# A change to a kernel

A Trainium2 kernel in raw Bass. Each change is traced through the code before it is run; then its result is given, and at the end why.

## The inputs

From the reference program:

~~~python
kernel_name = 'mk_gnn_ffn_d2_gnn_r16_7f3113'
~~~

The reference program's inputs, by name, type and shape:

~~~text
x: float32 [6250, 256]
src: int32 [106250]
dst: int32 [106250]
edge_attr_64: float32 [106250, 64]
L0_gnn_Wq: float32 [256, 256]
L0_gnn_bq: float32 [256]
L0_gnn_Wk: float32 [256, 256]
L0_gnn_bk: float32 [256]
L0_gnn_Wv: float32 [256, 256]
L0_gnn_bv: float32 [256]
L0_gnn_Wskip: float32 [256, 256]
L0_gnn_bskip: float32 [256]
L0_gnn_Wgate: float32 [1, 768]
L0_gnn_bgate: float32 [1]
L0_gnn_ln_w: float32 [256]
L0_gnn_ln_b: float32 [256]
L0_gnn_prelu_a: float32 []
L0_ffn_W_gat: float32 [256, 16]
L0_ffn_att_src: float32 [4, 4]
L0_ffn_att_dst: float32 [4, 4]
L0_ffn_b_gat: float32 [16]
L0_ffn_ln_gamma: float32 [16]
L0_ffn_ln_beta: float32 [16]
L0_ffn_W1: float32 [4, 256, 512]
L0_ffn_b1: float32 [4, 512]
L0_ffn_W2: float32 [4, 512, 256]
L0_ffn_b2: float32 [4, 256]
L0_ffn_edge_index: int32 [2, 65536]
L1_gnn_W: float32 [256, 256]
L1_gnn_W_e: float32 [64, 256]
L1_gnn_att_src: float32 [8, 32]
L1_gnn_att_dst: float32 [8, 32]
L1_gnn_att_edge: float32 [8, 32]
L1_gnn_bias: float32 [256]
L1_gnn_gamma: float32 [256]
L1_gnn_beta: float32 [256]
L1_ffn_Wr: float32 [256, 8]
L1_ffn_br: float32 [8]
L1_ffn_W1: float32 [8, 256, 256]
L1_ffn_b1: float32 [8, 256]
L1_ffn_g1: float32 [8, 256]
L1_ffn_be1: float32 [8, 256]
L1_ffn_m1: float32 [8, 256]
L1_ffn_v1: float32 [8, 256]
L1_ffn_W2: float32 [8, 256, 256]
L1_ffn_b2: float32 [8, 256]
L1_ffn_g2: float32 [8, 256]
L1_ffn_be2: float32 [8, 256]
L1_ffn_m2: float32 [8, 256]
L1_ffn_v2: float32 [8, 256]
L1_ffn_Wo: float32 [8, 256, 256]
L1_ffn_bo: float32 [8, 256]
~~~

## The kernel

This version passes the check below. Parts that the changes do not touch are left out, as marked.

~~~python
from contextlib import ExitStack
import numpy as np
import concourse.bass as bass
from concourse import mybir
F32 = mybir.dt.float32
BF16 = mybir.dt.bfloat16
I32 = mybir.dt.int32
ALU = mybir.AluOpType
ACT = mybir.ActivationFunctionType
AX = mybir.AxisListType.X
P = 128
N = 6250
D = 256
NODE_TILES = -(-N // P)
# ... lines 15 to 17 left out
ROWS = TPC * P
# ... lines 19 to 24 left out
U = 4
# ... lines 26 to 31 left out
        self.pairs = -(-self.edge_tiles // 2)
        self.tiles = 2 * self.pairs
# ... lines 34 to 40 left out
GRAPH = EdgeList("g", 106250)
HOP = EdgeList("f", HOPS + NP)
R = 16
ROUNDS = GRAPH.steps // R
RS = R // 2
assert ROUNDS * R == GRAPH.steps and ROUNDS == 58 and GRAPH.stops == GRAPH.real_stops
MASK = P + (P + 1) + P + P
EARLY = P + (P + 1)
class Tally:
    def __init__(self, eng, sem):
        self.eng, self.sem = eng, sem
        self.before, self.per, self.turn, self.here = 0, 0, 0, 0
    def loop(self, turn, per):
        self.before += self.here
        self.turn, self.per, self.here = turn, per, 0
# ... lines 56 to 58 left out
        self.turn, self.per, self.here = 0, 0, 0
# ... lines 60 to 68 left out
        for sem in self.sems:
            self.nc.gpsimd.sem_clear(sem)
            self.nc.release_semaphore(sem)
    def sb(self, name, shape, dt=F32):
        return self.ctx.enter_context(self.nc.sbuf_tensor(f"{self.name}_{name}", shape, dt))
# ... lines 74 to 77 left out
    def sem(self, name):
        self.sems.append(self.nc.alloc_semaphore(f"{self.name}_{name}"))
        return self.sems[-1]
# ... lines 81 to 109 left out
            dve.tensor_scalar(K["minus_col"][:, :], K["pcol"][:, :], -1.0, None, ALU.mult)
# ... lines 111 to 126 left out
def stage_sort(nc, T, K, places):
# ... lines 128 to 130 left out
    NT = NODE_TILES
# ... lines 132 to 158 left out
        loaded = s.sem("loaded")
# ... lines 160 to 311 left out
        self.early = 16 * 16
        self.pair = held("pair", [P, HOP_TILES, 2])
class Scatter:
    B = 8
    def __init__(self, s, places, first, last, loops=False, placed=None):
        self.places, self.loops, self.placed = places, loops, placed
        self.first, self.turns = first, (last - first) // (2 * self.B)
        assert self.turns * 2 * self.B == last - first
        self.pos = s.sb("scatter_pos", [P, 2, self.B], I32)
        self.pair = s.sb("scatter_pair", [P, 2, self.B, 2], I32)
        self.staged = s.sem("scatter_staged")
        self.put = [s.gather_sem("put0"), s.gather_sem("put1")]
    def pool(self, pool, T):
        of, B = self.places, self.B
        loops = NODE_TILES if self.loops else 0
        for c in range(loops):
            pool.indirect_dma_start(out=T["f_pairs"], out_offset=bass.IndirectOffsetOnAxis(ap=of.loop_pos[:, c:c + 1], axis=0),
                                    in_=of.loop_pair[:, c, :], in_offset=None).then_inc(self.put[0], 16)
        with pool.Fori(0, self.turns) as i:
            for h in range(2):
                at = self.first + (2 * i + h) * B
# ... lines 333 to 336 left out
                pool.tensor_copy(self.pos[:, h, :], of.pos[:, bass.ds(at, B)]).then_inc(self.staged, 1)
                pool.wait_ge(self.staged, 2 * i + h + 1)
                pool.nop(nofuse=True)
                for u in range(B):
                    pool.indirect_dma_start(out=T["f_pairs"],
                                            out_offset=bass.IndirectOffsetOnAxis(ap=self.pos[:, h, u:u + 1], axis=0),
                                            in_=self.pair[:, h, u, :], in_offset=None).then_inc(self.put[h], 16)
        for h in range(2):
            pool.wait_ge(self.put[h], 16 * (B * self.turns + loops * (1 - h)))
def stage_split(nc, T, K):
    n = HOP.edge_tiles
    with ExitStack() as ctx:
        s = Scope(nc, ctx, "p")
        pairs = s.sb("pairs", [P, n, 2], I32)
        ends = s.sb("ends", [P, 2, n], I32)
        loaded = s.sem("loaded")
# ... lines 353 to 356 left out
        def _(sp):
            sp.dma_start(pairs[:, :, :], T["f_pairs"].rearrange("(p n) c -> p n c", p=P)).then_inc(loaded, 16)
# ... lines 359 to 363 left out
        def _(dve):
            dve.wait_ge(loaded, 16)
            for k in range(2):
                dve.tensor_copy(ends[:, k, :], pairs[:, :, k]).then_inc(split, 1)
def stage_schedule(nc, T, K, L):
    B, W = L.blocks, L.blocks * P
    with ExitStack() as ctx:
        s = Scope(nc, ctx, "m" + L.name)
        last_i = s.sb("last_i", [P, L.pair_blocks], I32)
        last = s.sb("last", [P, L.pair_blocks])
# ... lines 374 to 387 left out
        i_row = s.sb("i_row", [1, W])
        j_row = s.sb("j_row", [1, W // 2])
# ... lines 390 to 399 left out
        loaded = s.sem("loaded")
# ... lines 401 to 428 left out
        def _(sp):
            sp.wait_ge(filled, 1)
            with nc.allow_non_contiguous_dma(reason="one destination of each pair of tiles"):
                sp.dma_start(last_i[:, 0:full // P], pair_rows[0:full, 2 * P - 1:2 * P].rearrange("(b p) a -> p (b a)", p=P)
                             ).then_inc(loaded, 16)
                sp.dma_start(last_i[0:rest, full // P:full // P + 1], pair_rows[full:L.pairs, 2 * P - 1:2 * P]).then_inc(loaded, 16)
# ... lines 435 to 437 left out
            sp.dma_start(T[L.name + "_i_row"].rearrange("(a s) -> a s", a=1), i_row_i[:, :]).then_inc(stored, 16)
            sp.dma_start(T[L.name + "_j_row"].rearrange("(a s) -> a s", a=1), j_row_i[:, :]).then_inc(stored, 16)
# ... lines 440 to 491 left out
        def _(pe):
# ... lines 493 to 503 left out
            for k in range(2):
                for b in range(B):
                    of = val[:, 0, b, :] if k == 0 else rel[:, b, :]
# ... lines 507 to 510 left out
class Norm:
    def __init__(self, s, turn=True):
# ... lines 513 to 546 left out
    def scalar(self, act, K, c):
        act.wait_ge(self.var_ready, c + 1)
        act.activation(self.sd[:, :], self.mv[:, :, 1], ACT.Sqrt, bias=K["eps"][:, 0:1]).then_inc(self.sd_ready, 1)
# ... lines 550 to 563 left out
def stage_l0_project(nc, T, K, places):
    with ExitStack() as ctx:
# ... lines 566 to 569 left out
        bias = s.sb("bias", [P, 4 * D])
        out = s.sb("out", [P, 2 * TPC, 4 * D])
        pq = s.ps("pq", [P, 2, 2 * 512])
        loaded = s.sem("loaded")
# ... lines 574 to 582 left out
        def _(sp):
            sp.sem_inc(stored, 64)
            n.load(sp, T["x0"], 0)
            for k, m in enumerate(names):
                sp.dma_start(w[:, k, :, :], T["L0_gnn_W" + m].rearrange("(a p) f -> p a f", p=P)).then_inc(loaded, 16)
                sp.dma_start(bias[:, k * D:(k + 1) * D], bcast_rows(T["L0_gnn_b" + m], P)).then_inc(loaded, 16)
# ... lines 589 to 604 left out
        def _(dve):
# ... lines 606 to 610 left out
            def add_bias(c, tiles):
                for t in tiles:
                    dve.wait_ge(projected, TPC * c + t + 1)
                    to = out[:, bass.ds(c % 2 * TPC + t, 1), :].rearrange("p a w -> p (a w)")
                    dve.tensor_tensor(to, pq[:, t % 2, :], bias[:, :], ALU.add).then_inc(biased, 1)
# ... lines 616 to 657 left out
def stage_dot(nc, T, K, L, score):
    H = 4
    STOPS = DEPTH * U // 2
    with ExitStack() as ctx:
# ... lines 662 to 664 left out
        i_row = s.sb("i_row", [1, L.stops], I32)
        spread = s.sb("spread", [P, DEPTH, U * P])
# ... lines 667 to 672 left out
        loaded = s.sem("loaded")
        spread_in = [s.sem(f"spread_in{h}") for h in range(DEPTH)]
# ... lines 675 to 682 left out
        rel_flat = T[L.name + "_rel_rows"].rearrange("s e -> (s e)")
        @block.sync
        def _(sp):
            sp.dma_start(src[:, :], T[L.name + "_src_t"]).then_inc(loaded, 16)
            sp.dma_start(i_row[:, :], T[L.name + "_i_row"][0:L.stops].rearrange("(a s) -> a s", a=1)).then_inc(loaded, 16)
            sp.dma_start(keys[:, :, :], rows_of(T["l0_k"])).then_inc(loaded, 16)
            with sp.Fori(0, L.turns) as i:
                for h in range(DEPTH):
                    g = i * DEPTH + h
                    sp.wait_ge(apart_ready, g + 1)
                    sp.dma_start(spread[:, h, :], rel_flat[bass.ds(g * U * P, U * P)].partition_broadcast(P)
                                 ).then_inc(spread_in[h], 16)
# ... lines 695 to 707 left out
        def _(act):
            act.sem_inc(apart_ready, DEPTH)
            act.sem_inc(hot_ready, DEPTH)
            with act.Fori(0, L.turns) as i:
                for h in range(DEPTH):
                    g = i * DEPTH + h
                    act.wait_ge(spread_in[h], 16 * (i + 1))
                    act.activation(apart[:, h, :], spread[:, h, :], ACT.Abs, bias=K["minus_col"][:, 0:1]).then_inc(apart_ready, 1)
                    act.wait_ge(apart_ready, DEPTH + g + 1)
                    act.wait_ge(keys_out, g + 1)
                    act.activation(hot[:, h, :], apart[:, h, :], ACT.Relu, scale=-1.0, bias=K["ones"][:, 0:1]).then_inc(hot_ready, 1)
# ... lines 719 to 749 left out
def stage_softmax(nc, T, K, L, H, scale, score, places=None):
    B, S = L.blocks, L.steps
    W = B * P
    with ExitStack() as ctx:
# ... lines 754 to 775 left out
        loaded = s.sem("loaded")
# ... lines 777 to 794 left out
        def _(sp):
            for to, of in ((key, "_key_rows"), (rel, "_rel_rows")):
                sp.dma_start(to[:, :, :], T[L.name + of].rearrange("(b s) e -> s b e", s=P)).then_inc(loaded, 16)
# ... lines 798 to 904 left out
        def _(pe):
# ... lines 906 to 924 left out
            for b in range(B):
                for k in range(2):
                    at = (b * 2 + k) * H
# ... lines 928 to 937 left out
def stage_sum(nc, T, K, L, H, W, weight, acc, table):
# ... lines 939 to 942 left out
    with ExitStack() as ctx:
        s = Scope(nc, ctx, "a" + L.name + str(H))
        rel = s.sb("rel", [P, L.steps])
        i_row = s.sb("i_row", [1, L.stops], I32)
# ... lines 947 to 950 left out
        loaded = s.sem("loaded")
# ... lines 952 to 965 left out
        def _(sp):
            sp.dma_start(src[:, :], T[L.name + "_src_t"]).then_inc(loaded, 16)
            sp.dma_start(i_row[:, :], T[L.name + "_i_row"][0:L.stops].rearrange("(a s) -> a s", a=1)).then_inc(loaded, 16)
# ... lines 969 to 998 left out
        def _(dve):
            def weigh(i, h):
                g = i * DEPTH + h
                dve.wait_ge(got_in[h], 16 * U * (i + 1))
                dve.tensor_copy(idx[:, h, :], src[:, bass.ds((g + DEPTH) % (LAST + 1) * U, U)]).then_inc(idx_ready, 1)
                dve.wait_ge(summed, g + 1)
                w = weight[:, bass.ds(g * U, U), :]
                dve.tensor_copy(rhs[:, h, :, W:W + H], w)
                dve.tensor_tensor(rhs[:, h, :, 0:W].rearrange("p u (h c) -> p u h c", h=H),
                                  got[:, h, :, :].rearrange("p u (h c) -> p u h c", h=H),
                                  w.unsqueeze(3).broadcast_to((P, U, H, C)), ALU.mult).then_inc(rhs_ready, 1)
            def tiles_of(i):
                return nc.values_load_multi_w_load_instructions(i_row[0:1, bass.ds(i * STOPS, STOPS)],
                                                                engines=[mybir.EngineType.DVE],
                                                                min_val=0, max_val=NODE_TILES - 1)[1]
# ... lines 1014 to 1056 left out
def over_tiles(ap, tiles=TPC):
# ... lines 1058 to 1063 left out
class EdgeScores:
    L, H, A = GRAPH, 8, 64
    TILES = 8
# ... lines 1067 to 1069 left out
    FULL = GRAPH.edges // (TILES * P)
    assert HALVES * TILES == GRAPH.tiles and FULL == HALVES - 1 and (CHUNKS - 1) * PER < HALVES <= CHUNKS * PER and PER % RING == 0
    def __init__(self, s):
        A, H = self.A, self.H
# ... lines 1074 to 1099 left out
        A, H = self.A, self.H
# ... lines 1101 to 1106 left out
    def load(self, act, T, n, slot):
        rows, to = T["edge_attr_64"], self.attr[:, slot, :, :]
# ... lines 1109 to 1112 left out
        at = self.FULL * self.TILES * P
        whole, odd = divmod(self.L.edges - at, P)
        act.dma_start(to[0:odd, whole, :], rows[at + whole * P:self.L.edges, :]).then_inc(self.odd_in, 16)
        act.wait_ge(self.odd_in, 16)
        act.dma_start(to[:, 0:whole, :], rows[at:at + whole * P, :].rearrange("(u p) a -> p u a", p=P)).then_inc(self.attr_in[slot], 16)
# ... lines 1118 to 1135 left out
    def score(self, pe, n, m):
        pe.wait_ge(self.attr_t_ready, 2 + n + 1)
        pe.wait_ge(self.edge_ready, n + 1)
        w = 2 * self.H
        for k in range(self.TILES // 2):
            mm = pe.matmul(self.p_edge[:, m % 2, k * w:(k + 1) * w], self.attr_t[:, m % 2, k, :], self.ve[:, :], start=True, stop=True)
        mm.then_inc(self.edge_out, 1)
def stage_l0_finish(nc, T, K, sums, places):
    H, W = 4, D
    E = EdgeScores
    with ExitStack() as ctx:
# ... lines 1147 to 1165 left out
        loaded = [s.sem("loaded0"), s.sem("loaded1")]
# ... lines 1167 to 1206 left out
        def _(dve):
# ... lines 1208 to 1212 left out
            def finish(c, h, turn):
                skip, x0, out = slot(skips, c), slot(x0s, c), slot(outs, c)
# ... lines 1215 to 1247 left out
        def _(act):
            def gates(c):
                act.wait_ge(z_ready, c + 1)
                act.activation(gate[:, :], z[:, :], ACT.Sigmoid, bias=g_bias[:, 0:1]).then_inc(gate_ready, 1)
# ... lines 1252 to 1281 left out
def stage_hop_project(nc, T, K):
    H, E = 4, 4
    W = H * E
    with ExitStack() as ctx:
# ... lines 1286 to 1289 left out
        row = s.sb("row", [P, TPC, W + H])
# ... lines 1291 to 1293 left out
        loaded = s.sem("loaded")
# ... lines 1295 to 1300 left out
        def _(sp):
# ... lines 1302 to 1305 left out
            with sp.Fori(0, CHUNKS) as c:
# ... lines 1307 to 1309 left out
                sp.dma_start(chunk_of(T["f_table"], c), row[:, :, :]).then_inc(stored, 16)
# ... lines 1311 to 1358 left out
def stage_masks(nc, T, K, L):
    B, W = L.blocks, L.blocks * P
    with ExitStack() as ctx:
# ... lines 1362 to 1366 left out
        mask = s.sb("mask", [P, B, MASK])
        ends = s.sb("ends", [ROUNDS, 1 + 2 * R])
        link = s.sb("link", [ROUNDS, 2 * R])
        loaded = s.sem("loaded")
# ... lines 1371 to 1377 left out
        def _(sp):
            for to, of in ((key, "_key_rows"), (rel, "_rel_rows")):
                sp.dma_start(to[:, :, :], T[L.name + of].rearrange("(b s) e -> s b e", s=P)).then_inc(loaded, 16)
            sp.wait_ge(filled, 1)
            with nc.allow_non_contiguous_dma(reason="the first and last destination of each step"):
                for k, at in enumerate((0, P - 1)):
                    sp.dma_start(ends[:, 1 + k:1 + 2 * R:2],
                                 key_rows[0:ROUNDS * R, at:at + 1].rearrange("(p r) a -> p (r a)", r=R)).then_inc(ends_in, 16)
                sp.dma_start(ends[1:ROUNDS, 0:1], key_rows[0:(ROUNDS - 1) * R, P - 1:P].rearrange("(p r) a -> p (r a)", r=R)[:, R - 1:R]
# ... lines 1387 to 1389 left out
            sp.dma_start(T[L.name + "_masks"].rearrange("(b s) e -> s b e", s=P), mask[:, :, :]).then_inc(stored, 16)
            sp.wait_ge(stored, 32)
        @block.vector
        def _(dve):
# ... lines 1394 to 1402 left out
            for k, at in enumerate((0, P - 1)):
                to = mask[:, :, EARLY + k * P:EARLY + (k + 1) * P]
                ins = dve.tensor_tensor(to, key[:, :, :], key[:, :, at:at + 1].broadcast_to((P, B, P)), ALU.not_equal)
            dlink.done(ins)
            dve.tensor_scalar(mask[:, :, P + 1:2 * P], mask[:, :, P + 1:2 * P], -BIG, None, ALU.mult)
            dve.tensor_scalar(mask[:, :, EARLY:MASK], mask[:, :, EARLY:MASK], -BIG, None, ALU.mult).then_inc(ready, 1)
# ... lines 1409 to 1411 left out
def stage_l1_edges(nc, T, K, acc):
    L, H, C = GRAPH, 8, 32
    V = C + 1
    WV = H * V
    ROW = WV + H
    NT = NODE_TILES
    B4 = R // U
    SUMS = 4
    assert 3 * RS % SUMS == 0
    with ExitStack() as ctx:
        s = Scope(nc, ctx, "w")
# ... lines 1423 to 1438 stand in the diff
        rel0 = s.sb("rel0", [H, ROUNDS])
        lane_i = s.sb("lane_i", [P, 2], I32)
        lane = s.sb("lane", [P, 2])
# ... lines 1442 to 1458 left out
        of = s.sb("of", [H, 2 * R + 2])
# ... lines 1460 to 1466 left out
        pd = s.ps("pd", [P, 512])
# ... lines 1468 to 1470 left out
        p_one, p_chain, p_tops = px[:, 0:P], px[0:H, P:P + 2 * R], px[:, 2 * P:2 * P + 2 * R]
        p_weight, p_fade = pwf[:, 0:P], pwf[:, P:P + H]
        loaded = s.sem("loaded")
# ... lines 1474 to 1480 stand in the diff
        got_in = [s.gather_sem(f"got_in{k}") for k in range(3)]
        idx_ready = s.sem("idx_ready")
        apart_ready = s.sem("apart_ready")
        spread_apart = s.sem("spread_apart")
        hot_t_ready = s.sem("hot_t_ready")
        expanded = s.sem("expanded")
        dst_taken = s.sem("dst_taken")
        based = s.sem("based")
        one_ready = s.sem("one_ready")
# ... lines 1490 to 1496 stand in the diff
        fade_ready = s.sem("fade_ready")
        fade_mat_ready = s.sem("fade_mat_ready")
        fade_out = s.sem("fade_out")
# ... lines 1500 to 1502 left out
        weights_out = s.sem("weights_out")
        rhs_ready = s.sem("rhs_ready")
        hot_ready = s.sem("hot_ready")
        summed = s.sem("summed")
        added = s.sem("added")
        block = ctx.enter_context(nc.Block())
# ... lines 1509 to 1539 stand in the diff
                sp.dma_start(rel0[:, :], T[L.name + "_rel_rows"][0:L.steps, 0:1].rearrange("(p r) a -> p (r a)", r=R)[:, 0]
# ... lines 1541 to 1561 stand in the diff
            pool.iota(cols_i[:, :], pattern=[[1, P]], base=0, channel_multiplier=0).then_inc(iotas, 1)
            def gather(p, k, free):
                pool.wait_ge(idx_ready, p + 1)
                for b in range(B4):
                    if free:
                        pool.wait_ge(summed, RS * (p - 3) + 2 * b + 2)
# ... lines 1568 to 1577 left out
            gather(ROUNDS - 1, (ROUNDS - 1) % 3, True)
        @block.scalar
        def _(act):
            def make_hot(p, k, b):
                n = p * B4 + b
                if not isinstance(p, int) or n >= 3:
                    act.wait_ge(summed, 2 * n - 4)
                act.activation(hot[:, (k * B4 + b) % 3, :, :], apart[:, k, b * U:(b + 1) * U, :], ACT.Relu, scale=-1.0,
                               bias=K["ones"][:, 0:1]).then_inc(hot_ready, 1)
            def make_apart(p, k, b):
# ... lines 1588 to 1610 stand in the diff
                hot_t_of(0)
                hot_of(-1, 1)
                hot_t_of(1)
                apart_of(0)
                hot_of(-1, 2)
                hot_t_of(2)
                if now_:
                    act.wait_ge(drop_ready, p + 1)
                    act.activation(fade[:, :], drop[:, :], ACT.Exp).then_inc(fade_ready, 1)
                apart_of(1)
                hot_t_of(3)
                hot_of(-1, 3)
                apart_of(2)
# ... lines 1624 to 1641 stand in the diff
            link.done(dve.memset(links[:, :, :], -BIG))
# ... lines 1643 to 1649 stand in the diff
            link.done(split_in_three(dve, link, to_dst[:, :, :], [parts[:, :, k, :] for k in range(3)]))
            dve.sem_inc(parts_ready, 1)
            dve.wait_ge(iotas, 2)
            dve.tensor_scalar(lane_i[:, 0:1], lane_i[:, 0:1], H.bit_length() - 1, None, ALU.arith_shift_right)
            dve.tensor_scalar(lane_i[:, 1:2], lane_i[:, 1:2], H - 1, None, ALU.bitwise_and)
            link.done(dve.tensor_scalar(cols_i[:, :], cols_i[:, :], H - 1, None, ALU.bitwise_and))
            dve.tensor_copy(cols[:, :], cols_i[:, :])
            link.done(dve.tensor_copy(lane[:, :], lane_i[:, :]))
# ... lines 1658 to 1665 stand in the diff
                if isinstance(p, int) and p == 0:
                    dve.wait_ge(edge_in, 16)
                for n in range(RS):
                    ins = dve.tensor_tensor(base[:, 2 * n:2 * n + 2, :], got[:, k, 2 * n:2 * n + 2, WV:ROW],
                                            edge[:, bass.ds(pair[n] * 2, 2), :], ALU.add)
                dve.wait_ge(expanded, B4 * (p + 1))
                dve.tensor_reduce(from_dst[:, :, :], pd[:, 0:R * 3 * H].rearrange("p (r k h) -> p r h k", k=3, h=H), AX, ALU.add
                                  ).then_inc(dst_taken, 1)
                dve.wait_ge(dst_taken, p + 1)
                dve.tensor_tensor(base[:, :, :], base[:, :, :], from_dst[:, :, :], ALU.add).then_inc(based, 1)
                dve.wait_ge(based, p + 1)
                flat = base[:, :, :].rearrange("p r h -> p (r h)")
                dve.scalar_tensor_tensor(one[:, :], flat, 0.2, flat, ALU.mult, ALU.max).then_inc(one_ready, 1)
            def spans(p):
                dve.wait_ge(early_in, 16 * (p + 1))
                dve.wait_ge(one_turned, p + 1)
                link.done(dve.tensor_tensor(now[:, :], p_one, early[:, 0:P], ALU.add))
                dve.tensor_tensor_scan(seg[:, :], early[:, P:2 * P], now[:, :], -BIG, ALU.add, ALU.max)
                link.done(dve.tensor_tensor_scan(bwd[:, ::-1], early[:, P + 1:2 * P + 1][:, ::-1], now[:, ::-1], -BIG, ALU.add, ALU.max))
                dve.tensor_scalar(ends[:, :, 0], diag[:, :], bwd[:, 0:1], None, ALU.mult)
                dve.tensor_scalar(ends[:, :, 1], diag[:, :], seg[:, P - 1:P], None, ALU.mult).then_inc(ends_ready, 1)
                dve.tensor_tensor(tops[:, :], seg[:, :], bwd[:, :], ALU.max).then_inc(early_free, 1)
            def chains(p):
                dve.tensor_copy(of[:, :], links[:, bass.ds(p, 1), :].rearrange("h a n -> h (a n)"))
                dve.wait_ge(chained, p + 1)
                link.done(dve.tensor_copy(chain[:, 1:2 * R + 1], p_chain))
                dve.tensor_tensor_scan(c_left[:, :], of[:, 0:2 * R + 1], chain[:, :], -BIG, ALU.add, ALU.max)
                link.done(dve.tensor_tensor_scan(c_right[:, ::-1], of[:, 1:2 * R + 2][:, ::-1], chain[:, ::-1], -BIG, ALU.add, ALU.max))
# ... lines 1694 to 1699 left out
            def differences(p):
# ... lines 1701 to 1704 left out
                link.done(dve.tensor_tensor(picked[:, :, :], p_tops.rearrange("p (r k) -> p r k", k=2),
                                            diag[:, :].unsqueeze(2).broadcast_to((P, R, 2)), ALU.mult))
                link.done(dve.tensor_reduce(mine[:, :], picked[:, :, :].rearrange("p r k -> p k r"), AX, ALU.add))
                dve.wait_ge(late_in, 16 * (p + 1))
# ... lines 1709 to 1715 stand in the diff
                w = p_weight[:, b * U * H:(b + 1) * U * H].rearrange("p (u h) -> p u h", h=H)
                dve.tensor_tensor(rows, rows, w.unsqueeze(3).broadcast_to((P, U, H, V)), ALU.mult).then_inc(rhs_ready, 1)
            def add(p, k, n, tile):
                g = p * RS + n
                dve.wait_ge(summed, g + 1)
                dve.wait_ge(added, p * (RS + 1) + n + 1)
                to = acc[:, bass.ds(tile, 1), :].rearrange("p a w -> p (a w)")
# ... lines 1723 to 1746 stand in the diff
                    weigh(p - 1, one_back, 1)
                    add(p - 1, one_back, 0, tile[2])
                    add(p - 1, one_back, 1, tile[3])
                if now_:
                    chains(p)
                if behind:
# ... lines 1753 to 1766 stand in the diff
            round_(1, 1, 0, True, True, False)
            done = link.here
            round_(2, 2, 0, True, True, True)
            done = link.here - done
            with dve.Fori(0, 17) as i:
                link.loop(i, 3 * done)
                for k in range(3):
                    round_(3 * i + 3 + k, k, i + 1, True, True, True)
            link.leave(17)
            for p in range(54, ROUNDS):
                round_(p, p % 3, p // 3, True, True, True)
            round_(ROUNDS, ROUNDS % 3, 0, False, True, True)
            round_(ROUNDS + 1, (ROUNDS + 1) % 3, 0, False, False, True)
        @block.tensor
        def _(pe):
            pe.wait_ge(parts_ready, 1)
            def expand(p, b, tile):
                pe.wait_ge(hot_t_ready, p * B4 + b + 1)
                if b == 0 and not (isinstance(p, int) and p == 0):
# ... lines 1786 to 1792 stand in the diff
                pe.wait_ge(rhs_ready, p * B4 + b + 1)
                pe.wait_ge(hot_ready, p * B4 + b + 1)
                for n in range(2 * b, 2 * b + 2):
                    if not isinstance(p, int) or p * RS + n >= SUMS:
                        pe.wait_ge(added, p * (RS + 1) + n - SUMS + 2 + (n - SUMS) // RS)
                    for u in range(2 * n, 2 * n + 2):
                        mm = pe.matmul(pa[:, (k * RS + n) % SUMS, 0:WV], hot[:, (k * B4 + b) % 3, u - b * U, :], got[:, k, u, 0:WV],
                                       start=(u == 2 * n), stop=(u == 2 * n + 1))
                    mm.then_inc(summed, 1)
            def hop(p, b):
# ... lines 1803 to 1811 left out
                else:
                    pe.wait_ge(fade_mat_ready, p + 1)
                    if not isinstance(p, int) or p:
                        pe.wait_ge(rhs_ready, B4 * p)
                    pe.matmul(p_fade, first_hot[:, :], fade_mat[:, :], start=True, stop=True).then_inc(fade_out, 1)
                    pe.wait_ge(exp_ready, p + 1)
# ... lines 1818 to 1824 stand in the diff
                def hop_of(n):
                    if now_:
                        hop(p, n)
                def expand_of(b):
                    if ahead:
                        expand(p + 1, b, tile)
                hop_of(0)
                sums_of(0)
                expand_of(0)
                hop_of(1)
                sums_of(1)
                expand_of(1)
                hop_of(2)
                sums_of(2)
                expand_of(2)
                expand_of(3)
                sums_of(3)
                hop_of(3)
            round_(-1, 2, True, False, False)
            round_(0, 0, True, True, False)
            round_(1, 1, True, True, True)
            with pe.Fori(0, 18) as i:
                for k in range(3):
                    round_(3 * i + 2 + k, (2 + k) % 3, True, True, True)
            round_(56, 2, True, True, True)
            round_(57, 0, False, True, True)
            round_(58, 1, False, False, True)
def stage_hop_sum(nc, T, K, weight, rows, acc):
    L, H, W = HOP, 4, 16
# ... lines 1854 to 1857 left out
    with ExitStack() as ctx:
# ... lines 1859 to 1862 left out
        i_row = s.sb("i_row", [1, L.stops], I32)
# ... lines 1864 to 1867 left out
        loaded = s.sem("loaded")
# ... lines 1869 to 1876 left out
        def _(sp):
            sp.dma_start(rel[:, :], T[L.name + "_rel_t"]).then_inc(loaded, 16)
            sp.dma_start(i_row[:, :], T[L.name + "_i_row"][0:L.stops].rearrange("(a s) -> a s", a=1)).then_inc(loaded, 16)
        @block.scalar
        def _(act):
            act.wait_ge(rel_ready, 1)
            with act.Fori(0, L.turns) as i:
                for h in range(1, DEPTH, 2):
# ... lines 1885 to 1887 left out
                    for u in range(U):
                        act.activation(apart[:, b, u, :], K["frow"][:, :], ACT.Abs, bias=minus_rel[:, bass.ds(g * U + u, 1)]
                                       ).then_inc(apart_ready, 1)
                    act.wait_ge(apart_ready, U * (i * DEPTH // 2 + b + 1))
                    act.activation(hot[:, h, :, :], apart[:, b, :, :], ACT.Relu, scale=-1.0, bias=K["ones"][:, 0:1]
                                   ).then_inc(hot_ready[1], 1)
        @block.vector
        def _(dve):
# ... lines 1896 to 1900 left out
            link.done(dve.tensor_tensor(rows[:, :, :].rearrange("p s (h c) -> p s h c", h=H),
                                        rows[:, :, :].rearrange("p s (h c) -> p s h c", h=H),
                                        weight[:, :, :].unsqueeze(3).broadcast_to((P, L.steps, H, C)), ALU.mult))
# ... lines 1904 to 1913 left out
            with dve.Fori(0, L.turns) as i:
                _, tile = nc.values_load_multi_w_load_instructions(i_row[0:1, bass.ds(i * STOPS, STOPS)],
                                                                   engines=[mybir.EngineType.DVE], min_val=0, max_val=NODE_TILES - 1)
# ... lines 1917 to 1942 left out
def stage_hop_gate(nc, T, K, acc):
    H, E, NT = 4, 4, NODE_TILES
    W = H * E
    with ExitStack() as ctx:
# ... lines 1947 to 1958 left out
        at = s.sb("at", [P, NT, E])
        first = s.sb("first", [P, NT])
# ... lines 1961 to 1964 left out
        loaded = s.sem("loaded")
# ... lines 1966 to 2032 left out
def stage_hop_scores_and_experts(nc, T, K, score, kept):
    L, H, W, KEEP = HOP, 4, 20, 16
    E, F = 4, 2 * D
    FC = F // P
# ... lines 2037 to 2047 left out
    with ExitStack() as ctx:
# ... lines 2049 to 2052 left out
        spread = s.sb("spread", [P, DEPTH, U * P])
# ... lines 2054 to 2057 left out
        i_row = s.sb("i_row", [1, L.stops], I32)
# ... lines 2059 to 2070 left out
        pd = s.ps("pd", [P, 2, 512])
        loaded = s.sem("loaded")
        spread_in = [s.sem(f"spread_in{h}") for h in range(DEPTH)]
# ... lines 2074 to 2092 left out
        rel_flat = T[L.name + "_rel_rows"].rearrange("s e -> (s e)")
        @block.sync
        def _(sp):
# ... lines 2096 to 2098 left out
            sp.dma_start(i_row[:, :], T[L.name + "_i_row"][0:L.stops].rearrange("(a s) -> a s", a=1)).then_inc(loaded, 16)
# ... lines 2100 to 2104 left out
            with sp.Fori(0, CHUNKS) as c:
                for k in range(SLOTS):
                    g, h = c * SLOTS + k, k % DEPTH
                    sp.wait_ge(hot_ready, g + 1)
                    sp.dma_start(spread[:, h, :], rel_flat[bass.ds(g * U * P, U * P)].partition_broadcast(P)
                                 ).then_inc(spread_in[h], 16)
# ... lines 2111 to 2135 left out
        def _(act):
# ... lines 2137 to 2151 left out
            with act.Fori(0, CHUNKS) as c:
                for k in range(SLOTS):
                    g, h = c * SLOTS + k, k % DEPTH
                    act.wait_ge(spread_in[h], 16 * (c * (SLOTS // DEPTH) + k // DEPTH + 1))
                    act.activation(spread[:, h, :], spread[:, h, :], ACT.Abs, bias=K["minus_col"][:, 0:1]).then_inc(apart_ready, 1)
                    act.wait_ge(apart_ready, DEPTH + g + 1)
                    act.wait_ge(dst_out, g + 1)
                    act.activation(hot[:, h, :], spread[:, h, :], ACT.Relu, scale=-1.0, bias=K["ones"][:, 0:1]).then_inc(hot_ready, 1)
                    if k == SLOTS // 2:
                        n.scalar(act, K, c + 1)
                    for kind, e, f in pieces[k]:
                        if kind == "up":
                            act.wait_ge(up, (c * E + e) * FC + f + 1)
                            act.activation(hid[:, e % 2, f, :].rearrange("p (h r) -> p h r", h=2), ph[:, f % 2, :, 0:HALF], ACT.Gelu,
                                           bias=b1[:, e * FC + f:e * FC + f + 1]).then_inc(hid_ready, 1)
# ... lines 2167 to 2210 left out
        def _(pe):
# ... lines 2212 to 2223 left out
            with pe.Fori(0, CHUNKS) as c:
                pe.wait_ge(xt_ready, c + 1)
                for k in range(SLOTS):
                    g, h = c * SLOTS + k, k % DEPTH
                    if h == 0:
                        _, tile = nc.values_load_multi_w_load_instructions(
                            i_row[0:1, bass.ds((c * (SLOTS // DEPTH) + k // DEPTH) * STOPS, STOPS)],
                            engines=[mybir.EngineType.PE], min_val=0, max_val=NODE_TILES - 1)
# ... lines 2232 to 2256 left out
def stage_l1_project(nc, T, K):
    H, E = 8, 4
    V = D // H + 1
    WV = H * V
    with ExitStack() as ctx:
# ... lines 2262 to 2269 left out
        row = s.sb("row", [P, TPC, WV + H])
# ... lines 2271 to 2274 left out
        loaded = s.sem("loaded")
# ... lines 2276 to 2293 left out
        def _(sp):
# ... lines 2295 to 2305 left out
            def back(c):
                sp.wait_ge(src_ready, c + 1)
                sp.dma_start(chunk_of(T["l1_table"], c), row[:, :, :]).then_inc(row_stored, 16)
# ... lines 2309 to 2329 left out
        def _(dve):
# ... lines 2331 to 2346 left out
            def back(c):
# ... lines 2348 to 2352 left out
                dve.tensor_reduce(row[:, :, WV:WV + H], by_head(t1[:, :, :]), AX, ALU.add).then_inc(src_ready, 1)
# ... lines 2354 to 2400 left out
def stage_l1_finish(nc, T, K, sums):
    H, W = 8, D
    V = W // H + 1
    with ExitStack() as ctx:
# ... lines 2405 to 2408 left out
        bias = s.sb("bias", [P, D])
# ... lines 2410 to 2416 left out
        loaded = [s.sem("loaded0"), s.sem("loaded1")]
# ... lines 2418 to 2471 left out
def stage_experts3(nc, T, K):
    E = 8
    BN_EPS = 0.001
    with ExitStack() as ctx:
# ... lines 2476 to 2499 left out
        loaded = s.sem("loaded")
# ... lines 2501 to 2526 left out
        def _(sp):
# ... lines 2528 to 2546 left out
            at = (CHUNKS - 1) * ROWS
            full = (N - at) // P
            acc = acc_of(CHUNKS - 1)
            sp.dma_start(T["out"][at:at + full * P, :].rearrange("(t p) f -> p t f", p=P), acc[:, 0:full, :]).then_inc(stored, 16)
            at += full * P
            sp.dma_start(T["out"][at:N, :], acc[0:N - at, full, :]).then_inc(stored, 16)
# ... lines 2553 to 2622 left out
        def _(act):
            act.wait_ge(var_ready, 1)
            act.activation(sdv[:, :, :], par[:, :, 4, :], ACT.Sqrt, bias=bn_eps[:, 0:1]).then_inc(bn_sd, 1)
# ... lines 2626 to 2637 left out
            def chunk(c, more):
                for k, (layer, e) in enumerate(order):
                    to = (h1, h2)[layer]
                    for f in range(2):
                        act.wait_ge(up, c * PER + 2 * k + f + 1)
                        act.activation(to[:, e % 2, f, :].rearrange("p (h r) -> p h r", h=2), ph[:, f, :, 0:HALF], ACT.Relu,
                                       scale=bn[:, layer, 0, 2 * e + f:2 * e + f + 1],
                                       bias=bn[:, layer, 1, 2 * e + f:2 * e + f + 1]).then_inc(act_done, 1)
# ... lines 2646 to 2657 left out
        def _(pe):
# ... lines 2659 to 2671 left out
            def layer(c, which, e):
# ... lines 2673 to 2675 left out
                of = (xt[:, :, :], h1[:, e % 2, :, :])[which]
# ... lines 2677 to 2683 left out
            def last(c, e):
# ... lines 2685 to 2721 left out
    for L in (GRAPH, HOP):
# ... lines 2723 to 2744 left out
        T[name] = nc.dram_tensor("tmp_" + name, shape, dt).ap()
    with ExitStack() as ctx:
        K = {name: ctx.enter_context(nc.sbuf_tensor("const_" + name, shape, F32)) for name, shape in
             (("frow", [P, P]), ("pcol", [P, 1]), ("minus_col", [P, 1]), ("ident", [P, P]), ("below", [P, P]), ("ones", [P, P]), ("eps", [P, 1]))}
# ... lines 2749 to 2790 left out
~~~

## The check

Each version is built for the chip and then run in the instruction-level simulator with its race detector on. The run must end, and the outputs must be finite and agree with the reference within bounds. A version can fail by a data race, a semaphore race, a deadlock, NaN or inf, wrong values, a read of memory that it has not written, or a refusal by the build. The simulator fills memory that was never written with NaN and refuses most reads of bytes that still belong to an earlier tile.

## Change 1, to the kernel above

~~~diff
--- before.py
+++ after.py
@@ -1423,16 +1423,16 @@
         src = s.sb("src", [P, L.steps], I32)
         rel = s.sb("rel", [P, L.steps])
         i_row = s.sb("i_row", [1, L.stops], I32)
-        j_row = s.sb("j_row", [1, L.stops], I32)
+        ij_row = s.sb("ij_row", [1, ROUNDS + 2, 2 * RS], I32)
         idx = s.sb("idx", [P, 3, R], I32)
         got = s.sb("got", [P, 3, R, ROW])
         edge = s.sb("edge", [P, L.tiles, H])
-        spread = s.sb("spread", [P, 3, U * P])
+        spread = s.sb("spread", [P, B4, U * P])
         to_dst = s.sb("to_dst", [P, NT, H])
         parts = s.sb("parts", [P, NT, 3, H], BF16)
         apart = s.sb("apart", [P, 3, R, P], BF16)
         hot = s.sb("hot", [P, 3, U, P])
-        hot_t = s.sb("hot_t", [P, 2, U * P], BF16)
+        hot_t = s.sb("hot_t", [P, B4, U * P], BF16)
         early = s.sb("early", [P, EARLY])
         late = s.sb("late", [P, 2 * P])
         links = s.sb("links", [H, ROUNDS, 2 * R + 2])
@@ -1474,7 +1474,7 @@
         iotas = s.sem("iotas")
         set_up = s.sem("set_up")
         parts_ready = s.sem("parts_ready")
-        spread_in = [s.sem(f"spread_in{k}") for k in range(3)]
+        spread_in = [s.sem(f"spread_in{b}") for b in range(B4)]
         early_in = s.sem("early_in")
         late_in = s.sem("late_in")
         edge_in = s.sem("edge_in")
@@ -1490,7 +1490,6 @@
         one_turned = s.sem("one_turned")
         ends_ready = s.sem("ends_ready")
         early_free = s.sem("early_free")
-        late_free = s.sem("late_free")
         chained = s.sem("chained")
         tops_ready = s.sem("tops_ready")
         drop_ready = s.sem("drop_ready")
@@ -1509,31 +1508,33 @@
         rel_flat = T[L.name + "_rel_rows"].rearrange("s e -> (s e)")
         WHY = "the numbers of tiles are clamped where they are made"
         DVE, PE = mybir.EngineType.DVE, mybir.EngineType.PE
-        def values(row, at, n, engine):
-            return nc.values_load_multi_w_load_instructions(row[0:1, bass.ds(at, n)], engines=[engine], min_val=0,
-                                                            max_val=(NT if row is i_row else L.pairs) - 1,
+        def values(of, engine):
+            return nc.values_load_multi_w_load_instructions(of, engines=[engine], min_val=0, max_val=L.pairs - 1,
                                                             skip_runtime_bounds_check_because=WHY)[1]
+        def tiles(found):
+            return [nc.s_assert_within(x, 0, NT - 1, skip_runtime_bounds_check_because=WHY) for x in found]
+        def mask_rows(p, a, b):
+            return T[L.name + "_masks"][bass.ds(p * R, R), a:b].unsqueeze(1).broadcast_to((R, H, b - a))
+        def load_masks(dma, p):
+            dma.dma_start(early[:, :], mask_rows(p, 0, EARLY)).then_inc(early_in, 16)
+            dma.dma_start(late[:, :], mask_rows(p, EARLY, MASK)).then_inc(late_in, 16)
         @block.sync
         def _(sp):
-            def spread_rel(p, k, b):
-                m = p * B4 + b
-                if not isinstance(p, int) or m >= 3:
-                    sp.wait_ge(hot_t_ready, m - 2)
-                sp.dma_start(spread[:, (k * B4 + b) % 3, :], rel_flat[bass.ds(m * (U * P), U * P)].partition_broadcast(P)
-                             ).then_inc(spread_in[(k * B4 + b) % 3], 16)
-            def mask_rows(p, a, b):
-                return T[L.name + "_masks"][bass.ds(p * R, R), a:b].unsqueeze(1).broadcast_to((R, H, b - a))
-            def early_masks(p):
-                sp.dma_start(early[:, :], mask_rows(p, 0, EARLY)).then_inc(early_in, 16)
-            def late_masks(p):
-                sp.dma_start(late[:, :], mask_rows(p, EARLY, MASK)).then_inc(late_in, 16)
-            spread_rel(0, 0, 0)
-            spread_rel(0, 0, 1)
-            spread_rel(0, 0, 2)
+            def spread_rel(p):
+                for b in range(B4):
+                    if not isinstance(p, int):
+                        sp.wait_ge(hot_t_ready, (p - 1) * B4 + b + 1)
+                    sp.dma_start(spread[:, b, :], rel_flat[bass.ds((p * B4 + b) * (U * P), U * P)].partition_broadcast(P)
+                                 ).then_inc(spread_in[b], 16)
             sp.dma_start(src[:, :], T[L.name + "_src_t"]).then_inc(loaded, 16)
             sp.dma_start(rel[:, :], T[L.name + "_rel_t"]).then_inc(loaded, 16)
-            for row, name in ((i_row, "_i_row"), (j_row, "_j_row")):
-                sp.dma_start(row[:, :], T[L.name + name][0:L.stops].rearrange("(a s) -> a s", a=1)).then_inc(loaded, 16)
+            sp.dma_start(i_row[:, :], T[L.name + "_i_row"][0:L.stops].rearrange("(a s) -> a s", a=1)).then_inc(loaded, 16)
+            first = RS - 2
+            sp.dma_start(ij_row[:, 1, 2:RS], T[L.name + "_i_row"][0:first].rearrange("(a s) -> a s", a=1)).then_inc(loaded, 16)
+            sp.dma_start(ij_row[:, 2:ROUNDS + 2, 0:RS],
+                         T[L.name + "_i_row"][first:first + ROUNDS * RS].rearrange("(a p s) -> a p s", a=1, s=RS)).then_inc(loaded, 16)
+            sp.dma_start(ij_row[:, 0:ROUNDS, RS:2 * RS],
+                         T[L.name + "_j_row"][0:L.stops].rearrange("(a p s) -> a p s", a=1, s=RS)).then_inc(loaded, 16)
             sp.dma_start(to_dst[:, :, :], T["l1_adst"]).then_inc(loaded, 16)
             sp.dma_start(edge[:, :, :], T[L.name + "_edge"]).then_inc(edge_in, 16)
             with nc.allow_non_contiguous_dma(reason="one value of each round"):
@@ -1541,21 +1542,9 @@
                              .partition_broadcast(H)).then_inc(loaded, 16)
             sp.wait_ge(set_up, 1)
             sp.dma_start(links[:, :, 1:1 + 2 * R], T[L.name + "_links"].partition_broadcast(H)).then_inc(loaded, 16)
-            early_masks(0)
-            late_masks(0)
-            spread_rel(0, 0, 3)
-            def round_(p, k):
-                for b in range(2):
-                    spread_rel(p + 1, (k + 1) % 3, b)
-                sp.wait_ge(early_free, p + 1)
-                early_masks(p + 1)
-                for b in range(2, B4):
-                    spread_rel(p + 1, (k + 1) % 3, b)
-                sp.wait_ge(late_free, p + 1)
-                late_masks(p + 1)
-            with sp.Fori(0, ROUNDS // 3) as i:
-                for k in range(3):
-                    round_(3 * i + k, k)
+            spread_rel(0)
+            with sp.Fori(1, ROUNDS) as p:
+                spread_rel(p)
         @block.gpsimd
         def _(pool):
             pool.iota(lane_i[:, :], pattern=[[0, 2]], base=0, channel_multiplier=1).then_inc(iotas, 1)
@@ -1588,23 +1577,22 @@
                 for u in range(b * U, (b + 1) * U):
                     ins = act.activation(apart[:, k, u, :], K["frow"][:, :], ACT.Abs, bias=rel[:, bass.ds(p * R + u, 1)])
                 ins.then_inc(apart_ready, 1)
-            def make_hot_t(p, k, b, turn):
+            def make_hot_t(p, b):
                 m = p * B4 + b
-                n = k * B4 + b
-                act.wait_ge(spread_in[n % 3], 16 * (B4 * turn + n // 3 + 1))
-                act.activation(spread[:, n % 3, :], spread[:, n % 3, :], ACT.Abs, bias=K["minus_col"][:, 0:1]).then_inc(spread_apart, 1)
+                act.wait_ge(spread_in[b], 16 * (p + 1))
+                act.activation(spread[:, b, :], spread[:, b, :], ACT.Abs, bias=K["minus_col"][:, 0:1]).then_inc(spread_apart, 1)
                 act.wait_ge(spread_apart, m + 1)
-                if not isinstance(p, int) or m >= 2:
-                    act.wait_ge(expanded, m - 1)
-                act.activation(hot_t[:, b % 2, :], spread[:, n % 3, :], ACT.Relu, scale=-1.0,
+                if not isinstance(p, int) or p:
+                    act.wait_ge(expanded, m - B4 + 1)
+                act.activation(hot_t[:, b, :], spread[:, b, :], ACT.Relu, scale=-1.0,
                                bias=K["ones"][:, 0:1]).then_inc(hot_t_ready, 1)
-            def round_(p, k, turn, ahead, now_, behind):
+            def round_(p, k, ahead, now_, behind):
                 def hot_of(q, b):
                     if (behind if q == -1 else now_):
                         make_hot(p + q, (k + q) % 3, b)
                 def hot_t_of(b):
                     if ahead:
-                        make_hot_t(p + 1, (k + 1) % 3, b, turn + (k + 1) // 3)
+                        make_hot_t(p + 1, b)
                 def apart_of(b):
                     if ahead:
                         make_apart(p + 1, (k + 1) % 3, b)
@@ -1624,18 +1612,21 @@
                 if now_:
                     act.wait_ge(diff_ready, p + 1)
                     act.activation(exps[:, :], now[:, :], ACT.Exp).then_inc(exp_ready, 1)
+                    if ahead:
+                        load_masks(act, p + 1)
                 hot_of(0, 0)
                 apart_of(3)
+            load_masks(act, 0)
             act.wait_ge(set_up, 2)
-            round_(-1, 2, -1, True, False, False)
-            round_(0, 0, 0, True, True, False)
-            round_(1, 1, 0, True, True, True)
+            round_(-1, 2, True, False, False)
+            round_(0, 0, True, True, False)
+            round_(1, 1, True, True, True)
             with act.Fori(0, 18) as i:
                 for k in range(3):
-                    round_(3 * i + 2 + k, (2 + k) % 3, i + (2 + k) // 3, True, True, True)
-            round_(56, 2, 18, True, True, True)
-            round_(57, 0, 19, False, True, True)
-            round_(58, 1, 19, False, False, True)
+                    round_(3 * i + 2 + k, (2 + k) % 3, True, True, True)
+            round_(56, 2, True, True, True)
+            round_(57, 0, False, True, True)
+            round_(58, 1, False, False, True)
         @block.vector
         def _(dve):
             link = Tally(dve, s.sem("dve"))
@@ -1643,7 +1634,7 @@
             dve.sem_inc(set_up, 1)
             dve.memset(acc[:, :, :], 0.0)
             link.done(dve.memset(chain[:, 0:1], -BIG))
-            dve.wait_ge(loaded, 7 * 16)
+            dve.wait_ge(loaded, 9 * 16)
             link.done(dve.tensor_scalar(rel[:, :], rel[:, :], -1.0, None, ALU.mult))
             dve.sem_inc(set_up, 1)
             dve.tensor_copy(idx[:, :, :], src[:, 0:3 * R].rearrange("p (k r) -> p k r", r=R)).then_inc(idx_ready, 3)
@@ -1658,8 +1649,7 @@
             dve.tensor_scalar(diag[:, :], K["frow"][:, 0:R], lane[:, 0:1], None, ALU.is_equal)
             dve.tensor_scalar(of_head[:, :], K["frow"][:, 0:H], lane[:, 1:2], None, ALU.is_equal)
             link.done(dve.tensor_scalar(to_head[:, :], cols[:, :], K["pcol"][0:H, 0:1], None, ALU.is_equal))
-            def score(p, k, turn):
-                pair = values(j_row, p * RS, RS, DVE)
+            def score(p, k, turn, pair):
                 dve.wait_ge(got_in[k], 16 * R * (turn + 1))
                 if not isinstance(p, int) or p + 3 < ROUNDS:
                     dve.tensor_copy(idx[:, k, :], src[:, bass.ds((p + 3) % ROUNDS * R, R)]).then_inc(idx_ready, 1)
@@ -1709,7 +1699,6 @@
                 dve.wait_ge(early_free, p + 1)
                 for k in range(2):
                     link.done(dve.scalar_tensor_tensor(tops[:, :], late[:, k * P:(k + 1) * P], mine[:, k:k + 1], tops[:, :], ALU.add, ALU.max))
-                dve.sem_inc(late_free, 1)
                 dve.tensor_tensor(now[:, :], now[:, :], tops[:, :], ALU.subtract).then_inc(diff_ready, 1)
             def weigh(p, k, b):
                 rows = got[:, k, b * U:(b + 1) * U, 0:WV].rearrange("p u (h v) -> p u h v", h=H)
@@ -1723,24 +1712,25 @@
                 dve.tensor_tensor(to, to, pa[:, (k * RS + n) % SUMS, 0:WV], ALU.add).then_inc(added, 1)
             def fade_first(p, tile):
                 dve.wait_ge(fade_out, p + 1)
-                dve.wait_ge(weights_out, p + 1)
                 if not isinstance(p, int) or p:
                     dve.wait_ge(added, p * (RS + 1))
                 to = acc[:, bass.ds(tile, 1), :].rearrange("p a (h v) -> p (a h) v", h=H)
                 dve.scalar_tensor_tensor(to, p_fade.unsqueeze(2).broadcast_to((P, H, V)), 1.0, to, ALU.add, ALU.mult).then_inc(added, 1)
             def round_(p, k, turn, now_, behind, late_adds):
                 one_back, two_back = (k - 1) % 3, (k - 2) % 3
+                n = 2 * RS if now_ else RS if behind else 2
+                found = values(ij_row[0:1, bass.ds(p, 1), 0:n].rearrange("a p s -> a (p s)"), DVE)
+                tile = tiles(found[0:min(n, RS)])
                 if now_:
-                    score(p, k, turn)
-                first = 0 if late_adds else 2
-                last = RS if behind else 2
-                tile = [None] * first + list(values(i_row, (p - 1) * RS - 2 + first, last - first, DVE))
+                    score(p, k, turn, found[RS:n])
+                if behind:
+                    dve.wait_ge(weights_out, p)
+                    weigh(p - 1, one_back, 0)
                 if late_adds:
                     add(p - 2, two_back, RS - 2, tile[0])
                     add(p - 2, two_back, RS - 1, tile[1])
                 if behind:
                     fade_first(p - 1, tile[2])
-                    weigh(p - 1, one_back, 0)
                 if now_:
                     spans(p)
                 if behind:
@@ -1753,14 +1743,13 @@
                     weigh(p - 1, one_back, 2)
                     add(p - 1, one_back, 2, tile[4])
                     add(p - 1, one_back, 3, tile[5])
-                if behind:
                     weigh(p - 1, one_back, 3)
                 if now_:
                     differences(p)
                 if behind:
                     add(p - 1, one_back, 4, tile[6])
                     add(p - 1, one_back, 5, tile[7])
-            score(0, 0, 0)
+            score(0, 0, 0, values(ij_row[0:1, 0, RS:2 * RS], DVE))
             spans(0)
             chains(0)
             differences(0)
@@ -1786,7 +1775,7 @@
                     pe.wait_ge(dst_taken, p)
                 for u in range(U):
                     r = b * U + u
-                    mm = pe.matmul(pd[:, r * 3 * H:(r + 1) * 3 * H], hot_t[:, b % 2, u * P:(u + 1) * P],
+                    mm = pe.matmul(pd[:, r * 3 * H:(r + 1) * 3 * H], hot_t[:, b, u * P:(u + 1) * P],
                                    parts[:, bass.ds(tile[r // 2], 1), :, :].rearrange("p a k h -> p (a k h)"), start=True, stop=True)
                 mm.then_inc(expanded, 1)
             def sums(p, k, b):
@@ -1818,7 +1807,7 @@
                     pe.transpose(p_weight, exps[:, :], K["ident"][:, :]).then_inc(weights_out, 1)
             def round_(p, k, ahead, now_, behind):
                 if ahead:
-                    tile = values(i_row, (p + 1) * RS, RS, PE)
+                    tile = tiles(values(i_row[0:1, bass.ds((p + 1) * RS, RS)], PE))
                 def sums_of(b):
                     if behind:
                         sums(p - 1, (k - 1) % 3, b)
~~~

### Trace

1. Hunks in order.
- h1: `j_row` replaced by `ij_row` [1, 60, 16]; `spread` 3→4 slots; `hot_t` 2→4 slots.
- h2: `spread_in` 3→4 semaphores.
- h3: `late_free` removed.
- h4: new `values`/`tiles`; mask loads become `load_masks`; `spread_rel(p)` per round; three DMAs fill `ij_row`.
- h5: SP loop becomes `Fori(1, ROUNDS)`; mask loads and the waits on `early_free`, `late_free` leave SP.
- h6: `make_hot_t` uses slot b, waits on `spread_in[b]`, `expanded`.
- h7: ACT issues `load_masks` after the Exp.
- h8: `loaded` 7→9 × 16.
- h9: `score` takes `pair`.
- h10: `late_free` increment dropped.
- h11: `weights_out` wait moves before `weigh(…,0)`, which moves ahead of the adds; one register load per round.
- h12: merged `if behind`; first `score` loads from `ij_row`.
- h13, h14: PE slot `hot_t[:, b]`, `tiles(values(...))`.

2. Constants: R=16, RS=8, B4=4, ROUNDS=58, steps 928. `loaded` DMAs: src, rel, i_row, three `ij_row`, to_dst, rel0, links = 9, matching `9 * 16`. Space: `spread` +2048 B, `hot_t` +2048 B, `ij_row` 3840 B less `j_row` (464 entries: 1856 B). About 6 KiB of growth; the total cannot be formed because `acc` and other tiles are left out.

3. `ij_row` writes. Row 1, columns 2:8, gets i[0:6]. Rows 2..59, columns 0:8, get i[6+(p-2)·8+s] = i[(p-1)·8-2+s], the old index formula. Rows 0..57, columns 8:16, get j. The last source index is 6+464 = 470. GRAPH has 106250 edges: 831 tiles, 416 pairs, 832 tiles, so 928 steps span 8 blocks and the DRAM row `_i_row` has W // 2 = 512 entries; 470 fits inside. The j rearrange into 58×8 needs `L.stops` = 464, consistent with the old read at `p * RS` up to 57·8+8. Unwritten: row 0 columns 0:8, row 1 columns 0:2, rows 58 and 59 columns 8:16. The DMAs are disjoint.

4. `ij_row` reads. `score(0, …)` reads row 0, 8:16: written. `round_(58, …, False, True, True)`: n = 8, row 58, 0:8: written. `round_(59)`: n = 2, row 59, 0:2 = i[462], i[463]: written. Middle p=30: n=16, i[230..237] and j[240..247], matching the old indices.
Does `round_(1, 1, 0, True, True, False)` stay inside written bytes? There `now_` is true, so n = 16 and `values(ij_row[0:1, bass.ds(1, 1), 0:16]…)` loads columns 0 and 1 of row 1. The only DMA to the left half of row 1 is `ij_row[:, 1, 2:RS]`. No printed memset covers `ij_row`; the DVE set-up lines shown clear `links`, `acc` and `chain`. The old code avoided these entries with `first = 0 if late_adds else 2`. So 8 bytes that no instruction of this stage wrote are read into registers. The values go unused since `late_adds` is false and the bounds check is skipped, but the load itself touches them. Stages allocate through scoped `sbuf_tensor` and many stages precede this one, so these bytes are either unwritten or still an earlier tile's, and the simulator refuses a read of the latter. This occurs on every schedule.

5. Register load width: 16 values at once on DVE, where the old code loaded 8 and 8 in one round. In the loop, pair values and tile values are live together; the Trainium skill does not say how many registers are available. Bounds: `max_val=L.pairs - 1` = 415 covers both kinds, and `tiles` narrows to 48.

6. `spread` ring. SP round p, slot b waits `hot_t_ready >= (p-1)·4+b+1`, the Relu that last read slot b: p=1,b=0 → 1; p=57,b=3 → 228. ACT makes hot_t for rounds 0..57 (ahead for p = -1..56), total 232. ACT waits `spread_in[b] >= 16(p+1)`; one DMA per slot is in flight. `spread_rel(0)` comes after `set_up >= 1`, which DVE raises after the memset without needing ACT. Closed by the `hot_t_ready` wait.

7. `hot_t` ring. Overwriting slot b for round p waits `expanded >= m-3`, that is (p-1)·4+b+1, the increment on the last matmul of `expand(p-1, b)`. PE waits `hot_t_ready >= p·4+b+1` before reading. This wait is looser than the old `m - 1`, so it adds no cycle. Both directions are ordered.

8. Mask reloads on ACT. `load_masks(act, p+1)` follows `act.wait_ge(diff_ready, p + 1)`. `early` is read in `spans(p)`, whose last instruction increments `early_free`; DVE waits `early_free >= p+1` in `differences` before the subtract that raises `diff_ready`. The scans reading `early` are covered by `link.done`. `late` is read by two `scalar_tensor_tensor`, each wrapped in `link.done`, before the subtract. The body of `Tally.done` is left out; its use before the old `sem_inc(late_free)` shows it as a wait. Both overwrites are ordered through `diff_ready`. Counts: load 0 up front, loads 1..57 from rounds 0..56, total 58, matching `early_in >= 16·58` at p=57. The next load is issued only after DVE has passed both waits for the previous one, so the semaphores carry one DMA at a time. ACT is an HWDGE queue, and no cast is involved. `load_masks(act, 0)` has no wait, like the old first loads of DRAM masks from an earlier stage.

9. Deadlock through masks? `spans(p+1)` needs ACT past `diff_ready >= p+1`, raised by `differences(p)` earlier on DVE. ACT's earlier waits in round p: `hot_of(-1,3)` needs `summed` from sums(p-1, 0), which needs `weigh(p-1,0)`, issued before `spans(p)`. The Exp already sat on this path, as `weights_out` depends on it, so no new cycle forms.

10. Reordered `weigh(p-1, …, 0)`. It waits `weights_out >= p`, raised at PE `hop(p-1,3)`, after `sums_of(3)` of round p-2. That sums covers n = 6, 7 and waits `added` for n-4 = 2, 3 of round p-2, done in DVE round p-1. The late adds are not needed, so moving `weigh` ahead of them does not block. `fade_first` remains after the `weights_out` wait in program order, which keeps its read of `pwf` away from the PE transpose into the same bank. With `rhs_ready` one step earlier, PE runs sums(p-1,0) for n = 0, 1, waiting `added >= (p-1)·9 + n - 3`, the adds n+4 of round p-2 that freed those `pa` slots; the late adds read slots 6%4, 7%4 offsets, different slots. The next PE write to `pwf` waits `rhs_ready >= 4p`; the ordering against `fade_first`'s read follows from DVE program position before weigh 3, as before. `got` rows weighed are those scored in the previous round.

11. Weighing. The semaphore counts, rings and reorderings close at the lines quoted in steps 6 to 10. Space and register pressure cannot be decided from the printed lines and would give a build refusal only possibly. The certain fault is in step 4: DVE round 1 loads `ij_row[0, 1, 0:2]`, bytes no DMA of this stage writes. A pass remains possible if the register load of stale bytes is tolerated, as the values are unused. The forecast is a refused read of unwritten or earlier-tile memory at that load.

Verdict before the run: it reads memory that it has not written, or goes out of bounds (chance of passing: 22 in 100).

### Result

The version read memory that it had not written, or went out of bounds.

~~~text
RuntimeError: Attempt to read data for sbuf tensor w_ij_row (id: 289) accessed memory that's potentially conflicting with
  - y_y (line 73, 
~~~

## Trying a fix

Step 4 found it: `w_ij_row` is `ij_row`, whose row 1, columns 0:2 round 1 loads unwritten. Line 73, in `sb`, belongs to the earlier `y_y`; the message is cut there. The repair starts that load at column 2, restoring the old `first` rule instead of inventing data.

~~~diff
--- before.py
+++ after.py
@@ -1720,6 +1720,7 @@
                 one_back, two_back = (k - 1) % 3, (k - 2) % 3
                 n = 2 * RS if now_ else RS if behind else 2
-                found = values(ij_row[0:1, bass.ds(p, 1), 0:n].rearrange("a p s -> a (p s)"), DVE)
-                tile = tiles(found[0:min(n, RS)])
+                first = 0 if late_adds else 2
+                found = [None] * first + list(values(ij_row[0:1, bass.ds(p, 1), first:n].rearrange("a p s -> a (p s)"), DVE))
+                tile = [None] * first + tiles(found[first:min(n, RS)])
                 if now_:
                     score(p, k, turn, found[RS:n])
~~~

Round 1 now loads columns 2:16, all written by the `_i_row` and `_j_row` DMAs, and the two None entries keep `tile[2]` and `found[RS:n]` in place. Other rounds keep `first` at 0. No semaphore count or tile size changes. The new load has 14 values, fewer than the 16 already built. The remaining risk is a later race or wrong value that the early stop hid; the trace's counts speak against it. Chance of passing: 77 in 100.

The patched version passed the check.

The pass confirms that a load starting at column 2 in round 1 removes the refused read, and that it hid no second fault that the check can see; the patched version was not run on a chip. The patch cures the fault. It gives up nothing of the change: each round keeps its single load, and no wait is added. By the printed lines no other load of `ij_row` reaches an unwritten entry, so nothing else needs mending.

## Why change 1 failed

The deciding rule comes from the check: the simulator refuses most reads of bytes that still belong to an earlier tile, this register load's included, even when the values go unused. Before the change, `first = 0 if late_adds else 2` skipped these entries.

By the code, `tile[0]` and `tile[1]` are used only under `if late_adds`, and the bounds checks are skipped, so the stale values reach no address on a chip (not run); only the checker objects.

The trace in hindsight. The forecast was right, and step 4 decided it.

Two details do not touch the verdict. In step 3, 470 is the end of the slice `first:first + ROUNDS * RS`, so the last source index is 469. In step 8, the old first mask loads stood after `sp.wait_ge(set_up, 1)` on SP.

Steps 3 (`L.stops`, DRAM row length) and 8 (`Tally.done`) rested on left-out lines. The first run settles one doubt of step 11: the simulator refuses the load although the values go unused. The pass of the patched version settles the other: space and registers suffice for a load of 14 values in round 1 and of up to 16 in later rounds.

To carry over. When separate register loads are merged into one load over a packed index table, list which cells each DMA writes and check the peeled first and last rounds against that list. An offset such as `first = 0 if late_adds else 2` that the merge drops may mark cells with no writer.
